# A change to a kernel

A Trainium2 kernel in raw Bass. Each change is traced through the code before it is run; then its result is given, and at the end why.

## The inputs

From the reference program:

~~~python
kernel_name = 'mk_conv_preact_d1_conv_nhwc768_8fdda3'
_drawn_inputs = setup_inputs
def setup_inputs(seed: int = 0):
    np.random.seed(seed)
    _w = jnp.asarray
    def _rec_inputs():
        import jax
        import jax.numpy as jnp
        _gk = jax.random.key(seed)
        x = 7.572e-06 + 1 * jax.random.normal(jax.random.fold_in(_gk, 1), (64, 14, 14, 768), jnp.float32)
        return x
    x = _rec_inputs()
    def _L0_conv_setup():
        import jax, jax.numpy as jnp
        import numpy as np
        B, H, W = (64, 14, 14)
        DIM, NH, LORA = (768, 12, 4)
        HD = DIM // NH
        key = jax.random.key(seed)
        ks = jax.random.split(key, 12)
        s = 0.02
        return {'x': jax.random.normal(ks[0], (B, H, W, DIM), dtype=jnp.float32), 'qkv_w': jax.random.normal(ks[1], (3 * DIM, DIM), dtype=jnp.float32) * s, 'qkv_b': jax.random.normal(ks[2], (3 * DIM,), dtype=jnp.float32) * s, 'proj_w': jax.random.normal(ks[3], (DIM, DIM), dtype=jnp.float32) * s, 'proj_b': jax.random.normal(ks[4], (DIM,), dtype=jnp.float32) * s, 'la_q': jax.random.normal(ks[5], (LORA, DIM), dtype=jnp.float32) * s, 'lb_q': jax.random.normal(ks[6], (DIM, LORA), dtype=jnp.float32) * s, 'la_v': jax.random.normal(ks[7], (LORA, DIM), dtype=jnp.float32) * s, 'lb_v': jax.random.normal(ks[8], (DIM, LORA), dtype=jnp.float32) * s, 'rel_pos_h': jax.random.normal(ks[9], (2 * H - 1, HD), dtype=jnp.float32) * s, 'rel_pos_w': jax.random.normal(ks[10], (2 * W - 1, HD), dtype=jnp.float32) * s}
    _L0_conv_all = _L0_conv_setup()
    _L0_conv_in = {k: v for k, v in _L0_conv_all.items() if k in ('qkv_w', 'qkv_b', 'proj_w', 'proj_b', 'la_q', 'lb_q', 'la_v', 'lb_v', 'rel_pos_h', 'rel_pos_w', )}
    del _L0_conv_all
    return {
        "x": x,
        "L0_conv_qkv_w": _L0_conv_in["qkv_w"],
        "L0_conv_qkv_b": _L0_conv_in["qkv_b"],
        "L0_conv_proj_w": _L0_conv_in["proj_w"],
        "L0_conv_proj_b": _L0_conv_in["proj_b"],
        "L0_conv_la_q": _L0_conv_in["la_q"],
        "L0_conv_lb_q": _L0_conv_in["lb_q"],
        "L0_conv_la_v": _L0_conv_in["la_v"],
        "L0_conv_lb_v": _L0_conv_in["lb_v"],
        "L0_conv_rel_pos_h": _L0_conv_in["rel_pos_h"],
        "L0_conv_rel_pos_w": _L0_conv_in["rel_pos_w"],
    }
def setup_inputs(seed=0):
    import zlib
    import numpy as np
    out = dict(_drawn_inputs(seed))
    spreads = {}
    factors = {'L0_conv_qkv_b': 5.121,
     'L0_conv_proj_b': 2.778,
     'L0_conv_la_q': 8.0,
     'L0_conv_lb_q': 8.0,
     'L0_conv_la_v': 8.0,
     'L0_conv_lb_v': 8.0,
     'L0_conv_rel_pos_h': 8.0,
     'L0_conv_rel_pos_w': 8.0}
    for name, (base, spread) in spreads.items():
        noise = np.random.default_rng([zlib.crc32(name.encode()), seed]).standard_normal(out[name].shape)
        drawn = base * np.exp(spread * noise) if base else spread * noise
        out[name] = jnp.asarray(drawn.astype(out[name].dtype))
    for name, factor in factors.items():
        out[name] = (out[name] * factor).astype(out[name].dtype)
    return out
~~~

## The kernel

This version passes the check below. Parts that the changes do not touch are left out, as marked.

~~~python
from contextlib import ExitStack
import concourse.bass as bass
from concourse import mybir
F32 = mybir.dt.float32
F16 = mybir.dt.float16
U32 = mybir.dt.uint32
ALU = mybir.AluOpType
ACT = mybir.ActivationFunctionType
AX = mybir.AxisListType
RMAX = bass.bass_isa.ReduceOp.max
B, H, W, C = 64, 14, 14, 768
NH, HD = 12, 64
LORA = 4
GROUPS = 32
EPS = 1e-5
PAIRS = B // 2
TOK = H * W
HALF = TOK // 2
NT = 2 * TOK
CT = C // 128
HP = NH // 2
GP = C // GROUPS // CT
SW = H * 2 * HP
RC = 3
RCH = (H + RC - 1) // RC
REL_ONE = 4096.0
REL_EXP = float(8.0 / REL_ONE)
SCALE = HD ** -0.5
PHASE1 = [("Q", 0, 0), ("S", 1, 5, 1), ("T", 1, 5, 0), ("N", 1, 5, 1), ("P", 1, 4, 1),
          ("Q", 0, 1), ("T", 1, 5, 1), ("P", 1, 5, 0), ("Q", 0, 2), ("P", 1, 5, 1),
          ("Q", 0, 3), ("Q", 0, 4), ("Y", 1, 0),
          ("Q", 0, 5), ("Y", 1, 1), ("Z", 1, 0), ("Y", 1, 2), ("Z", 1, 1), ("R", 0, 0), ("Y", 1, 3),
          ("Z", 1, 2), ("R", 0, 1), ("Y", 1, 4), ("Z", 1, 3), ("R", 0, 2), ("R", 0, 3),
          ("Y", 1, 5), ("Z", 1, 4), ("R", 0, 4), ("K", 0, 0), ("Z", 1, 5), ("V", 0, 0), ("S", 0, 0, 0),
          ("N", 0, 0, 0), ("VX", 0, 0)]
NEXT = {1: ([("X", -1, 0)], [("X", -1, 1)]), 2: ([("X", -1, 2)], [("X", -1, 3)]),
        3: ([("X", -1, 4), ("X", -1, 5), ("M", -1, 0)], [("G", -1, 0)]), 4: ([("G", -1, 1)], [("H", -1, 0)]),
        5: ([("H", -1, 1), ("H", -1, 2)], [])}
def phase2():
    out = []
    for hp in range(1, HP):
        h = hp - 1
        middle, end = NEXT[hp]
        out += [("K", 0, hp), ("S", 0, h, 1), ("T", 0, h, 0), ("N", 0, h, 1)]
        if h:
            out.append(("P", 0, h - 1, 1))
        out += [("V", 0, hp)] + middle + [("S", 0, hp, 0), ("T", 0, h, 1), ("N", 0, hp, 0), ("P", 0, h, 0),
                         ("VX", 0, hp)] + end
    return out
MIDDLE = PHASE1 + phase2()
FIRST = [s for s in MIDDLE if s[1] != 1]
LAST = [s for s in MIDDLE if s[1] != -1]
TAIL = [s for s in MIDDLE if s[1] == 1]
LEAD = [s for s in MIDDLE if s[1] == -1]
RING_KINDS = ("Q", "K", "V", "VX", "R", "Y", "Z", "X", "G")
RING_STEPS = [s for s in MIDDLE if s[0] in RING_KINDS]
PER_PAIR = {"Q": 6, "K": 6, "V": 6, "VX": 6, "R": RCH, "Y": 6, "Z": 6, "X": 6, "G": 2}
def ring_bank(step):
    n = RING_STEPS.index(step)
    return (n + (n >= RING_STEPS.index(("Q", 0, 2))) + (n >= RING_STEPS.index(("Q", 0, 4)))) % 3
def ring_before(order, before, n):
    bank = ring_bank(order[n])
    for s in reversed(order[:n]):
        if s[0] in RING_KINDS and ring_bank(s) == bank:
            return s, 0
    for s in reversed(before):
        if s[0] in RING_KINDS and ring_bank(s) == bank:
            return s, 1
    return None, 0
class Turn:
    def __init__(self, q, par, half):
        self.q, self.par, self.half = q, par, half
    def of(self, old):
        if old == 0:
            return self
        if self.par == 0:
            return Turn(self.q - old, 1, self.half - (1 if old == 1 else 0))
        return Turn(self.q - old, 0, self.half + (1 if old == -1 else 0))
def wait(eng, sem, per, q, k):
    if isinstance(q, int):
        if per * q + k > 0:
            eng.wait_ge(sem, per * q + k)
    else:
        eng.wait_ge(sem, q * per + k)
def walk(eng, steps, loop_pairs=PAIRS - 2):
    steps(LEAD, [], Turn(-1, 1, -1))
    steps(FIRST, LEAD, Turn(0, 0, 0))
    with eng.Fori(0, loop_pairs // 2) as it:
        steps(MIDDLE, MIDDLE, Turn(it * 2 + 1, 1, it))
        steps(MIDDLE, MIDDLE, Turn(it * 2 + 2, 0, it + 1))
    n = loop_pairs + 1
    steps(LAST, MIDDLE, Turn(n, n % 2, n // 2))
    steps(TAIL, LAST, Turn(n + 1, (n + 1) % 2, (n + 1) // 2))
def build(nc, x, qkv_w, qkv_b, proj_w, proj_b, la_q, lb_q, la_v, lb_v, rel_h, rel_w, out, pairs=PAIRS):
    V, A, T, G = nc.vector, nc.scalar, nc.tensor, nc.gpsimd
    with ExitStack() as keep:
        def sb(stack, name, shape, dt):
            return stack.enter_context(nc.sbuf_tensor(name, shape, dt))
        w_hi = sb(keep, "w_hi", [128, CT, 4 * C], F16)
        w_lo = sb(keep, "w_lo", [128, CT, 4 * C], F16)
        rt_hi = sb(keep, "rt_hi", [128, 2, H, 64], F16)
        rt_lo = sb(keep, "rt_lo", [128, 2, H, 64], F16)
        k_one = sb(keep, "k_one", [128, 2, 2, NT], F16)
        k_two = sb(keep, "k_two", [128, 2, 2, NT], F16)
        ident = sb(keep, "ident", [128, 128], F32)
        gmean = sb(keep, "gmean", [128, 128], F32)
        bias = sb(keep, "bias", [128, 24], F32)
        pw = sb(keep, "pw", [128, 5], F32)
        inv = sb(keep, "inv", [128, 5], F32)
        exp_scale = sb(keep, "exp_scale", [128, 1], F32)
        neg_scale = sb(keep, "neg_scale", [128, 1], F32)
        rel_scale = sb(keep, "rel_scale", [128, 1], F32)
        rel_hi_scale = sb(keep, "rel_hi_scale", [128, 1], F32)
        y_scale = sb(keep, "y_scale", [128, 1], F32)
        prepare(nc, locals())
        attend(nc, locals(), pairs)
    return nc
def prepare(nc, g):
    V, A, T, G, sb = g["V"], g["A"], g["T"], g["G"], g["sb"]
    w_hi, w_lo, rt_hi, rt_lo, k_one = g["w_hi"], g["w_lo"], g["rt_hi"], g["rt_lo"], g["k_one"]
    ident, gmean, bias, pw, inv = g["ident"], g["gmean"], g["bias"], g["pw"], g["inv"]
    NR = 2 * H - 1
    with ExitStack() as own:
# ... lines 124 to 136 left out
        ring = own.enter_context(nc.psum_tensor("prep_ring", [128, 4, 512], F32))
        lora_ps = own.enter_context(nc.psum_tensor("lora_ps", [128, 4, 512], F32))
        sem = lambda name: own.enter_context(nc.semaphore(name))
# ... lines 140 to 144 left out
        turned, hi_made, lo_made = sem("turned"), sem("hi_made"), sem("lo_made")
# ... lines 146 to 149 left out
        @block.sync
        def _(sp):
            for i, src in enumerate([g["qkv_w"][0:C], g["qkv_w"][C:2 * C], g["qkv_w"][2 * C:3 * C], g["proj_w"]]):
                sp.dma_start(stage[:, CT * i:CT * i + CT, :],
                             src.rearrange("(j p) c -> p j c", p=128)).then_inc(w_in[i], 16)
        @block.scalar
        def _(act):
            act.dma_start(la[:, 0, :], g["la_q"]).then_inc(small_in, 16)
            act.dma_start(la[:, 1, :], g["la_v"]).then_inc(small_in, 16)
            act.dma_start(lbT[:, 0, :], g["lb_q"].rearrange("c r -> r c"),
                          allow_slow_non_contiguous=True).then_inc(small_in, 16)
            act.dma_start(lbT[:, 1, :], g["lb_v"].rearrange("c r -> r c"),
                          allow_slow_non_contiguous=True).then_inc(small_in, 16)
            act.dma_start(bias[:, 0:18], g["qkv_b"].rearrange("(j p) -> p j", p=128),
                          allow_slow_non_contiguous=True).then_inc(small_in, 16)
            act.dma_start(bias[:, 18:24], g["proj_b"].rearrange("(j p) -> p j", p=128),
                          allow_slow_non_contiguous=True).then_inc(small_in, 16)
            for copy in range(2):
                act.dma_start(rel[:, 0, copy, :], g["rel_h"]).then_inc(small_in, 16)
                act.dma_start(rel[:, 1, copy, :], g["rel_w"]).then_inc(small_in, 16)
            act.wait_ge(scaled, 1)
            for n, (grp, t, j0) in enumerate(turns):
                act.wait_ge(turned, n + 1)
                A.activation(w_hi[:, t, 128 * j0:128 * j0 + 384], ring[:, n % 4, 0:384], ACT.Copy,
                             scale=inv[:, grp:grp + 1]).then_inc(hi_made, 1)
            act.wait_ge(rel_ps_done, 1)
            for ax in range(2):
                A.activation(rel16[:, 0, ax, :], lora_ps[:, ax, 0:TOK], ACT.Copy,
                             scale=inv[:, 4:5]).then_inc(rel_hi_made, 1)
        @block.gpsimd
        def _(pool):
            count = [0]
            def step(ins):
                count[0] += 1
                ins.then_inc(pool_step, 1)
                pool.wait_ge(pool_step, count[0])
            step(G.memset(ident[:, :], 0.0))
            step(G.affine_select(out=ident[:, :], in_=ident[:, :], compare_op=ALU.not_equal, fill=1.0, base=0,
                                 pattern=[[-1, 128]], channel_multiplier=1))
            step(G.memset(gmean[:, :], 1.0 / GP))
            view = gmean[:, :].rearrange("p (a b) -> p a b", b=GP)
            step(G.affine_select(out=view, in_=view, compare_op=ALU.is_ge, fill=0.0, base=0,
                                 pattern=[[-GP, 128 // GP], [0, GP]], channel_multiplier=1))
            step(G.affine_select(out=view, in_=view, compare_op=ALU.is_ge, fill=0.0, base=GP - 1,
                                 pattern=[[GP, 128 // GP], [0, GP]], channel_multiplier=-1))
            step(G.memset(pick[:, :, :], 0.0))
            step(G.affine_select(out=pick[:, :, :], in_=pick[:, :, :], compare_op=ALU.not_equal, fill=1.0,
                                 base=1 - H, pattern=[[-1, H], [1, H]], channel_multiplier=1))
            step(G.memset(onehot[:, :], 0.0))
            for quad in range(4):
                view = onehot[:, :].rearrange("p (h w) -> p h w", h=H)
                pattern = [[-1, H], [0, W]] if quad % 2 == 0 else [[0, H], [-1, W]]
                for part in range(2):
                    step(G.affine_select(out=view, in_=view, compare_op=ALU.not_equal, fill=REL_ONE,
                                         base=-(32 * quad + 16 * part), pattern=pattern, channel_multiplier=1))
            step(G.memset(mask[:, :], 0.0))
            for at in range(16, 128, 16):
                step(G.affine_select(out=mask[:, :], in_=mask[:, :], compare_op=ALU.is_ge,
                                     fill=float(at // 16 % 2), base=at - 1, pattern=[[0, 1]],
                                     channel_multiplier=-1))
            G.memset(mx[:, :], 0.0).then_inc(consts_made, 1)
            pool.wait_ge(maxima, 1)
            G.partition_all_reduce(top[:, :], mx[:, :], 128, RMAX).then_inc(reduced, 1)
            pool.wait_ge(reduced, 1)
            for slot in range(2):
                for image in range(2):
                    keys = slice(TOK * image, TOK * image + TOK)
                    step(G.tensor_copy(k_one[64:128, slot, 0, keys], onehot[64:128, :]))
                    step(G.tensor_copy(k_one[0:64, slot, 1, keys], onehot[0:64, :]))
        @block.vector
        def _(dve):
            count = [0]
            def step(ins):
                count[0] += 1
                ins.then_inc(dve_step, 1)
                dve.wait_ge(dve_step, count[0])
            V.memset(expo[:, :], 0x7F800000)
            V.memset(rt_hi[:, :, :, :], 0.0)
            step(V.memset(rt_lo[:, :, :, :], 0.0))
            for n, j in enumerate(lora_tiles):
                dve.wait_ge(w_in[j // CT], 16)
                dve.wait_ge(lora_done, n + 1)
                V.tensor_tensor(stage[:, j, :].rearrange("p (a c) -> p a c", a=2),
                                stage[:, j, :].rearrange("p (a c) -> p a c", a=2),
                                lora_ps[:, 2 * (n % 2):2 * (n % 2) + 2, 0:384], ALU.add).then_inc(merged, 1)
            dve.wait_ge(merged, 12)
            dve.wait_ge(consts_made, 1)
            dve.wait_ge(w_in[1], 16)
            dve.wait_ge(w_in[3], 16)
            dve.wait_ge(small_in, 16 * 10)
            for i in range(4):
                V.tensor_reduce(mx[:, i:i + 1], stage[:, CT * i:CT * i + CT, :], AX.XY, ALU.max,
                                apply_absolute_value=True)
                V.tensor_reduce(bmx[:, i:i + 1], bias[:, CT * i:CT * i + CT], AX.X, ALU.max,
                                apply_absolute_value=True)
            step(V.tensor_reduce(mx[0:NR, 4:5], rel[:, :, 0, :], AX.XY, ALU.max, apply_absolute_value=True))
            step(V.tensor_tensor(mx[:, 0:3], mx[:, 0:3], bmx[:, 0:3], ALU.max))
            V.tensor_scalar(mx[:, :], mx[:, :], 1e-30, None, ALU.max).then_inc(maxima, 1)
            dve.wait_ge(reduced, 1)
            step(V.tensor_tensor(pw[:, :].bitcast(U32), top[:, :].bitcast(U32), expo[:, :], ALU.bitwise_and))
            step(V.tensor_scalar(tmp[:, :], pw[:, 4:5], 0.125, None, ALU.mult))
            step(V.tensor_tensor(pw[:, 1:2], pw[:, 1:2], tmp[:, :], ALU.max))
            step(V.reciprocal(inv[:, :], pw[:, :]))
            for i in range(3):
                step(V.tensor_scalar(bias[:, CT * i:CT * i + CT], bias[:, CT * i:CT * i + CT],
                                     inv[:, i:i + 1], None, ALU.mult))
            step(V.scalar_tensor_tensor(g["exp_scale"][:, :], pw[:, 0:1], SCALE, pw[:, 1:2], ALU.mult, ALU.mult))
            step(V.tensor_scalar(g["neg_scale"][:, :], g["exp_scale"][:, :], -1.0, None, ALU.mult))
            step(V.scalar_tensor_tensor(g["rel_scale"][:, :], pw[:, 4:5], REL_EXP, inv[:, 1:2], ALU.mult, ALU.mult))
            step(V.tensor_tensor(g["rel_hi_scale"][:, :], g["rel_scale"][:, :], mask[:, :], ALU.mult))
            step(V.tensor_tensor(g["y_scale"][:, :], pw[:, 3:4], pw[:, 2:3], ALU.mult))
            V.tensor_copy(tmp[:, :], pw[:, 0:1]).then_inc(scaled, 1)
            for n, (grp, t, j0) in enumerate(turns):
                dve.wait_ge(hi_made, n + 1)
                V.scalar_tensor_tensor(w_lo[:, t, 128 * j0:128 * j0 + 384], ring[:, n % 4, 0:384],
                                       inv[:, grp:grp + 1], w_hi[:, t, 128 * j0:128 * j0 + 384],
                                       ALU.mult, ALU.subtract).then_inc(lo_made, 1)
            for ax in range(2):
                dve.wait_ge(rel_hi_made, ax + 1)
                V.scalar_tensor_tensor(rel16[:, 1, ax, :], lora_ps[:, ax, 0:TOK], inv[:, 4:5],
                                       rel16[:, 0, ax, :], ALU.mult, ALU.subtract).then_inc(rel_lo_made, 1)
            dve.wait_ge(rel_lo_made, 2)
            for part, table in enumerate((rt_hi, rt_lo)):
                for head in range(2):
                    for at in (32 * head, 32 * head + 16):
                        rows = slice(64 * head, 64 * head + 64)
                        V.tensor_copy(table[rows, :, :, at:at + H],
                                      rel16[rows, part, :, :].rearrange("p a (r k) -> p a r k", r=H))
        @block.tensor
        def _(pe):
            pe.wait_ge(small_in, 16 * 10)
            pe.wait_ge(pool_step, 7)
            for n, j in enumerate(lora_tiles):
                if n >= 2:
                    pe.wait_ge(merged, n - 1)
                which, jj = n // CT, n % CT
                for half in range(2):
                    last = T.matmul(lora_ps[:, 2 * (n % 2) + half, 0:384],
                                    lbT[:, which, 128 * jj:128 * jj + 128],
                                    la[:, which, 384 * half:384 * half + 384], start=True, stop=True)
                last.then_inc(lora_done, 1)
            pe.wait_ge(merged, 12)
            for ax in range(2):
                last = T.matmul(lora_ps[:, ax, 0:TOK], rel[:, ax, :, :].rearrange("r c d -> r (c d)"),
                                pick[:, :, :].rearrange("r a b -> r (a b)"), start=True, stop=True)
            last.then_inc(rel_ps_done, 1)
            pe.wait_ge(w_in[1], 16)
            pe.wait_ge(w_in[3], 16)
            for n, (grp, t, j0) in enumerate(turns):
                if n >= 4:
                    pe.wait_ge(lo_made, n - 3)
                for i in range(3):
                    if grp < 3:
                        src = stage[:, j0 + i, :].rearrange("p (a b) -> p b a", b=CT)[:, t, :]
                    else:
                        src = stage[:, j0 + i, 128 * t:128 * t + 128]
                    last = T.transpose(ring[:, n % 4, 128 * i:128 * i + 128], src, ident[:, :])
                last.then_inc(turned, 1)
def attend(nc, g, pairs):
    V, A, T, G, sb = g["V"], g["A"], g["T"], g["G"], g["sb"]
    w_hi, w_lo, rt_hi, rt_lo = g["w_hi"], g["w_lo"], g["rt_hi"], g["rt_lo"]
    k_one, k_two = g["k_one"], g["k_two"]
# ... lines 312 to 316 left out
    with ExitStack() as own:
        S = lambda name, shape, dt: sb(own, name, shape, dt)
        sem = lambda name: own.enter_context(nc.semaphore(name))
# ... lines 320 to 345 left out
        var_eps = S("var_eps", [128, 2], F32)
        rstd = S("rstd", [128, 2], F32)
        minus_half = S("minus_half", [128, 2], F32)
        ring = own.enter_context(nc.psum_tensor("ring", [128, 3, 512], F32))
        score = own.enter_context(nc.psum_tensor("score", [128, 2, 512], F32))
        pT = own.enter_context(nc.psum_tensor("pT", [128, 2, 512], F32))
        o_ps = own.enter_context(nc.psum_tensor("o_ps", [128, 512], F32))
        x_in = [sem("x_in0"), sem("x_in1")]
        y_out = [sem("y_out0"), sem("y_out1")]
        q_copied, rel_copied = sem("q_copied"), sem("rel_copied")
        y_sb_free = sem("y_sb_free")
        done = {k: sem(f"done_{k}") for k in RING_KINDS}
        read = {k: sem(f"read_{k}") for k in RING_KINDS}
        hi_made = {k: sem(f"hi_made_{k}") for k in ("Q", "K", "VX", "R")}
        scores_done, neg_max_made, exps_done, probs_ready = (
            sem("scores_done"), sem("neg_max_made"), sem("exps_done"), sem("probs_ready"))
        pT_done, pT_hi_made, pT_lo_made = sem("pT_done"), sem("pT_hi_made"), sem("pT_lo_made")
        pv_done, o_hi_made, o_lo_made = sem("pv_done"), sem("o_hi_made"), sem("o_lo_made")
        row_max_made, row_inv_made = sem("row_max_made"), sem("row_inv_made")
        minus_half_made = sem("minus_half_made")
        stats_made, dev_made, rstd_made = sem("stats_made"), sem("dev_made"), sem("rstd_made")
        group_in, normed, xn_hi_made, xn_lo_made = sem("group_in"), sem("normed"), sem("xn_hi_made"), sem("xn_lo_made")
        block = own.enter_context(nc.Block())
        @block.sync
        def _(sp):
            def load(turn):
                q = turn.q
                if not (isinstance(q, int) and q < 2):
                    wait(sp, read["Z"], 6, q - 2, 6)
                sp.dma_start(x_sb[:, turn.par], x_rows[q]).then_inc(x_in[turn.par], 16)
            def store(turn, m):
                wait(sp, read["Z"], 6, turn.q, m + 1)
                sp.dma_start(out_rows[turn.q][:, :, 128 * m:128 * m + 128],
                             y_sb[:, m % 2]).then_inc(y_out[m % 2], 16)
            def copy_q_hi(turn):
                wait(sp, hi_made["Q"], 6, turn.q, 6)
                sp.dma_start(q_two[64:128, 0], q_one[0:64, 0]).then_inc(q_copied, 16)
                sp.dma_start(q_two[0:64, 1], q_one[64:128, 1]).then_inc(q_copied, 16)
            def copy_rel(turn):
                wait(sp, read["R"], RCH, turn.q, RCH)
                for head in range(2):
                    for ax in range(2):
                        at = 64 * (1 - head) + 32 * ax
                        sp.dma_start(q_one[at:at + 32, head],
                                     rel_sb[64 * ax + 32 * head:64 * ax + 32 * head + 32]).then_inc(rel_copied, 16)
            def steps(order, before, turn):
                if order not in (LEAD, TAIL):
                    copy_q_hi(turn)
                if order not in (LEAD, FIRST):
                    for m in range(5):
                        store(turn.of(1), m)
                if order not in (LEAD, TAIL):
                    copy_rel(turn)
                if order not in (LEAD, FIRST):
                    store(turn.of(1), 5)
                if order not in (LAST, TAIL):
                    load(turn.of(-1))
                if order is not LEAD and order is not TAIL:
                    if order is not FIRST:
                        for slot in range(2):
                            wait(sp, y_out[slot], 48, turn.q, 0)
                    sp.sem_inc(y_sb_free, 1)
            walk(sp, steps, pairs - 2)
            for slot in range(2):
                sp.wait_ge(y_out[slot], 16 * 3 * pairs)
        @block.tensor
        def _(pe):
            def steps(order, before, turn):
                for n, step in enumerate(order):
                    kind, old, k = step[:3]
                    t = turn.of(old)
                    if kind in RING_KINDS:
                        bank = ring_bank(step)
                        s, ago = ring_before(order, before, n)
                        if s is not None:
                            wait(pe, read[s[0]], PER_PAIR[s[0]], turn.q - ago - s[1], s[2] + 1)
                    if kind in ("Q", "K", "V"):
                        j = CT * "QKV".index(kind) + k
                        for c in range(CT):
                            if kind == "Q" and k == 0 and c % 2 == 0:
                                wait(pe, xn_lo_made, 3, t.q, c // 2 + 1)
                            for part, (w, xx) in enumerate(((w_hi, xn_hi), (w_hi, xn_lo), (w_lo, xn_hi))):
                                last = T.matmul(ring[:, bank, 0:NT], w[:, c, 128 * j:128 * j + 128],
# ... lines 429 to 431 left out
                    elif kind == "VX":
                        wait(pe, read["V"], 6, t.q, k + 1)
                        for i in range(4):
                            last = T.transpose(ring[0:HALF, bank, 128 * i:128 * i + 128],
                                               vT[:, k % 2, HALF * i:HALF * i + HALF], ident[:, :])
                        last.then_inc(done[kind], 1)
                    elif kind == "R":
                        if k == 0:
                            wait(pe, read["Q"], 6, t.q, 6)
                        T.matmul(ring[:, bank, 0:2], w_hi[:, 0, 0:128], w_hi[:, 0, 0:2], start=True, stop=True)
                        for i, row in enumerate(range(RC * k, min(RC * k + RC, H))):
                            for part, (tab, qq) in enumerate(((rt_hi, q_one), (rt_hi, q_two), (rt_lo, q_one))):
                                for ax in range(2):
                                    for head in range(2):
                                        rows = slice(64 * head, 64 * head + 64)
                                        to = slice(64 * ax + 32 * head, 64 * ax + 32 * head + 32)
                                        grid = qq[rows, head].rearrange("p a (b h w) -> p (a b) h w", b=2, h=H)
                                        mov = grid[:, :, row, :] if ax == 0 else grid[:, :, :, row]
                                        last = T.matmul(ring[to, bank, SW * i:SW * i + SW],
                                                        tab[rows, ax, row, 32 * head:32 * head + 32], mov,
                                                        start=(part == 0), stop=(part == 2))
                        last.then_inc(done[kind], 1)
                    elif kind == "S":
                        unit = 2 * k + step[3]
                        if unit == 0:
                            wait(pe, q_copied, 32, t.q, 32)
                            wait(pe, rel_copied, 64, t.q, 64)
                        wait(pe, read["K"], 6, t.q, k + 1)
                        wait(pe, exps_done, 12, t.q, unit)
                        c0 = TOK * step[3]
                        keys = slice(c0, c0 + TOK)
                        for half in range(2):
                            qs = slice(c0 + HALF * half, c0 + HALF * half + HALF)
                            to = slice(TOK * half, TOK * half + TOK)
                            for part, (qq, kk) in enumerate(((q_one, k_one), (q_two, k_two))):
                                for head in range(2):
                                    last = T.matmul(score[0:HALF, head, to], qq[:, head, k, qs],
                                                    kk[:, k % 2, head, keys], start=(part == 0), stop=(part == 1))
                        last.then_inc(scores_done, 1)
                    elif kind == "T":
                        unit = 2 * k + step[3]
                        wait(pe, probs_ready, 12, t.q, unit + 1)
                        wait(pe, pT_lo_made, 12, t.q, unit)
                        for head in range(2):
                            for kh in range(2):
# ... lines 477 to 482 left out
                    elif kind == "P":
                        unit = 2 * k + step[3]
                        wait(pe, pT_lo_made, 12, t.q, unit + 1)
                        wait(pe, read["VX"], 6, t.q, k + 1)
                        if step[3] == 0:
                            wait(pe, o_lo_made, 6, t.q, k)
                        c0 = TOK * step[3]
                        for kh in range(2):
# ... lines 491 to 497 left out
                    elif kind == "Y":
                        if k == 0:
                            wait(pe, o_lo_made, 6, t.q, 6)
                        j = 3 * CT + k
                        for c in range(HP):
# ... lines 503 to 506 left out
                    elif kind == "Z":
                        wait(pe, read["Y"], 6, t.q, k + 1)
                        for i in range(4):
                            last = T.transpose(ring[0:HALF, bank, 128 * i:128 * i + 128],
                                               yT[:, k % 2, HALF * i:HALF * i + HALF], ident[:, :])
                        last.then_inc(done[kind], 1)
                    elif kind == "X":
                        if k == 0:
                            wait(pe, x_in[t.par], 16, t.half, 16)
                        for i in range(4):
                            src = x_sb[:, t.par, i, :].rearrange("p (a b) -> p b a", b=CT)[:, k, :]
                            last = T.transpose(ring[:, bank, HALF * i:HALF * i + HALF], src, ident[0:HALF, 0:HALF])
                        last.then_inc(done[kind], 1)
                    elif kind == "G":
                        wait(pe, group_in, 2, t.q, k + 1)
                        src = mean_var[:, :, 0] if k == 0 else spread[:, :]
                        T.matmul(ring[:, bank, 0:2], gmean[:, :], src, start=True, stop=True).then_inc(done[kind], 1)
            walk(pe, steps, pairs - 2)
        @block.scalar
        def _(act):
            def steps(order, before, turn):
                for step in order:
                    kind, old, k = step[:3]
                    t = turn.of(old)
                    bank = ring_bank(step) if kind in RING_KINDS else 0
                    if kind in ("Q", "K"):
                        wait(act, done[kind], 6, t.q, k + 1)
                        j = CT * "QK".index(kind) + k
                        for head in range(2):
                            rows = slice(64 * head, 64 * head + 64)
                            to = q_one[rows, head, k, :] if kind == "Q" else k_one[rows, k % 2, head, :]
                            last = A.activation(to, ring[rows, bank, 0:NT], ACT.Identity, bias=bias[rows, j:j + 1])
                        last.then_inc(hi_made[kind], 1)
                    elif kind == "V":
                        wait(act, done[kind], 6, t.q, k + 1)
                        A.activation(vT[:, k % 2, :], ring[:, bank, 0:NT], ACT.Copy).then_inc(read["V"], 1)
                    elif kind == "VX":
                        wait(act, done[kind], 6, t.q, k + 1)
                        if not (order is FIRST and k < 2):
                            wait(act, pv_done, 12, t.q, 2 * k - 2)
                        A.activation(v_hi[:, k % 2].rearrange("p a b -> p (a b)"), ring[0:HALF, bank, :],
                                     ACT.Copy).then_inc(hi_made[kind], 1)
                    elif kind == "R":
                        wait(act, done[kind], RCH, t.q, k + 1)
                        wait(act, read["R"], RCH, t.q, max(k - 1, 0))
                        n = SW * min(RC, H - RC * k)
                        A.activation(rel_part[:, k % 2, 0:n], ring[:, bank, 0:n], ACT.Copy,
                                     scale=rel_hi_scale[:, :]).then_inc(hi_made[kind], 1)
                    elif kind == "N":
                        unit = 2 * k + step[3]
                        wait(act, neg_max_made, 12, t.q, unit + 1)
                        for i in range(4):
                            head, half = i // 2, i % 2
                            last = A.activation(prob[:, step[3], head, half, :],
                                                score[0:HALF, head, TOK * half:TOK * half + TOK], ACT.Exp,
                                                bias=neg_max[:, step[3], i:i + 1], scale=exp_scale[0:HALF, :],
                                                accum_out=row_sum[:, step[3], i:i + 1])
                        last.then_inc(exps_done, 1)
                    elif kind == "T":
                        unit = 2 * k + step[3]
                        wait(act, pT_done, 12, t.q, unit + 1)
                        if not (order is FIRST and unit < 2):
                            wait(act, pv_done, 12, t.q, unit - 1)
                        A.activation(pT_hi[:, step[3]], pT[0:HALF, :, 0:2 * TOK], ACT.Copy).then_inc(pT_hi_made, 1)
                    elif kind == "P" and step[3] == 1:
                        wait(act, pv_done, 12, t.q, 2 * k + 2)
                        A.activation(o_hi[:, k, :], o_ps[:, 0:NT], ACT.Identity,
                                     bias=bias[:, 2 * CT + k:2 * CT + k + 1]).then_inc(o_hi_made, 1)
                    elif kind == "Y":
                        wait(act, done[kind], 6, t.q, k + 1)
                        if k >= 2:
                            wait(act, done["Z"], 6, t.q, k - 1)
                        A.activation(yT[:, k % 2, :], ring[:, bank, 0:NT], ACT.Identity,
                                     bias=bias[:, 3 * CT + k:3 * CT + k + 1],
                                     scale=y_scale[:, :]).then_inc(read["Y"], 1)
                    elif kind == "X":
                        wait(act, done[kind], 6, t.q, k + 1)
                        if k == 0:
                            wait(act, xn_lo_made, 3, t.q, 0)
                        A.activation(xT[:, k, :], ring[:, bank, 0:NT], ACT.Copy).then_inc(read["X"], 1)
                    elif kind == "H":
                        wait(act, normed, 3, t.q, k + 1)
                        two = slice(2 * k, 2 * k + 2)
                        A.activation(xn_hi[:, t.par, two], xT[:, two, :], ACT.Copy).then_inc(xn_hi_made, 1)
            walk(act, steps, pairs - 2)
        @block.gpsimd
        def _(pool):
            def steps(order, before, turn):
                for step in order:
                    if step[0] == "G" and step[2] == 1:
                        t = turn.of(step[1])
                        wait(pool, read["G"], 2, t.q, 2)
                        G.tensor_tensor(rstd[:, :], var_eps[:, :], minus_half[:, :], ALU.pow).then_inc(rstd_made, 1)
                    elif step[0] == "H":
                        t = turn.of(step[1])
                        wait(pool, xn_hi_made, 3, t.q, step[2] + 1)
                        two = slice(2 * step[2], 2 * step[2] + 2)
                        G.tensor_tensor(xn_lo[:, t.par, two], xT[:, two, :], xn_hi[:, t.par, two],
                                        ALU.subtract).then_inc(xn_lo_made, 1)
            G.memset(minus_half[:, :], -0.5).then_inc(minus_half_made, 1)
            pool.wait_ge(minus_half_made, 1)
            walk(pool, steps, pairs - 2)
        @block.vector
        def _(dve):
            def steps(order, before, turn):
                for n, step in enumerate(order):
                    kind, old, k = step[:3]
                    t = turn.of(old)
                    bank = ring_bank(step) if kind in RING_KINDS else 0
                    if kind in ("Q", "K"):
                        wait(dve, hi_made[kind], 6, t.q, k + 1)
                        j = CT * "QK".index(kind) + k
                        for head in range(2):
                            rows = slice(64 * head, 64 * head + 64)
                            other = slice(64 - 64 * head, 128 - 64 * head)
                            if kind == "Q":
                                hi, lo = q_one[rows, head, k, :], q_two[rows, head, k, :]
                            else:
                                hi, lo = k_one[rows, k % 2, head, :], k_two[other, k % 2, head, :]
                                V.tensor_copy(k_two[rows, k % 2, head, :], hi)
                            last = V.scalar_tensor_tensor(lo, ring[rows, bank, 0:NT], bias[rows, j:j + 1], hi,
                                                          ALU.add, ALU.subtract)
                        last.then_inc(read[kind], 1)
                    elif kind == "VX":
                        wait(dve, hi_made[kind], 6, t.q, k + 1)
                        V.tensor_tensor(v_lo[:, k % 2].rearrange("p a b -> p (a b)"), ring[0:HALF, bank, :],
                                        v_hi[:, k % 2].rearrange("p a b -> p (a b)"),
                                        ALU.subtract).then_inc(read[kind], 1)
                    elif kind == "R":
                        wait(dve, hi_made[kind], RCH, t.q, k + 1)
                        n_rows = min(RC, H - RC * k)
                        for ax in range(2):
# ... lines 639 to 650 left out
                    elif kind == "S":
                        unit = 2 * k + step[3]
                        wait(dve, scores_done, 12, t.q, unit + 1)
                        V.tensor_reduce(row_max[:, step[3], :],
                                        score[0:HALF, :, 0:2 * TOK].rearrange("p a (b k) -> p a b k", b=2),
                                        AX.X, ALU.max).then_inc(row_max_made, 1)
                        wait(dve, row_max_made, 12, t.q, unit + 1)
                        V.tensor_scalar(neg_max[:, step[3], :], row_max[:, step[3], :], neg_scale[0:HALF, :], None,
                                        ALU.mult).then_inc(neg_max_made, 1)
                    elif kind == "N":
                        unit = 2 * k + step[3]
                        wait(dve, exps_done, 12, t.q, unit + 1)
                        V.reciprocal(row_inv[:, step[3], :], row_sum[:, step[3], :]).then_inc(row_inv_made, 1)
                        wait(dve, row_inv_made, 12, t.q, unit + 1)
                        for i in range(4):
                            pr = prob[:, step[3], i // 2, i % 2, :]
                            last = V.tensor_scalar(pr, pr, row_inv[:, step[3], i:i + 1], None, ALU.mult)
                        last.then_inc(probs_ready, 1)
                    elif kind == "T":
                        unit = 2 * k + step[3]
                        wait(dve, pT_hi_made, 12, t.q, unit + 1)
                        V.tensor_tensor(pT_lo[:, step[3]], pT[0:HALF, :, 0:2 * TOK], pT_hi[:, step[3]],
                                        ALU.subtract).then_inc(pT_lo_made, 1)
# ... lines 674 to 697 left out
                        V.tensor_copy(mean[:, :], ring[:, bank, 0:2]).then_inc(read["G"], 1)
# ... lines 699 to 706 left out
                        V.tensor_scalar(var_eps[:, :], ring[:, bank, 0:2], EPS, None, ALU.add).then_inc(read["G"], 1)
                    elif kind == "H":
                        if k == 0:
                            wait(dve, rstd_made, 1, t.q, 1)
                        for image in range(2):
                            part = xT[:, 2 * k:2 * k + 2, TOK * image:TOK * image + TOK]
                            last = V.tensor_scalar(part, part, mean[:, image:image + 1], rstd[:, image:image + 1],
                                                   ALU.subtract, ALU.mult)
                        last.then_inc(normed, 1)
            walk(dve, steps, pairs - 2)
_INS = ["x", "L0_conv_qkv_w", "L0_conv_qkv_b", "L0_conv_proj_w", "L0_conv_proj_b", "L0_conv_la_q",
        "L0_conv_lb_q", "L0_conv_la_v", "L0_conv_lb_v", "L0_conv_rel_pos_h", "L0_conv_rel_pos_w"]
def kernel(**inputs):
    import numpy as np
    import concourse.bacc as bacc
    from concourse.bass_utils import run_bass_kernel_spmd
    nc = bacc.Bacc("TRN2", target_bir_lowering=False, num_devices=1)
    arrays, args = {}, []
    for name in _INS:
        a = np.ascontiguousarray(inputs[name])
        arrays[f"in_{name}"] = a
        args.append(nc.dram_tensor(f"in_{name}", a.shape, mybir.dt.from_np(a.dtype), kind="ExternalInput").ap())
    args.append(nc.dram_tensor("out_0", (B, H, W, C), F32, kind="ExternalOutput").ap())
    build(nc, *args)
    r = run_bass_kernel_spmd(nc, [arrays], core_ids=[0])
    return r.results[0]["out_0"]
~~~

## The check

Each version is built for the chip and then run in the instruction-level simulator with its race detector on. The run must end, and the outputs must be finite and agree with the reference within bounds. A version can fail by a data race, a semaphore race, a deadlock, NaN or inf, wrong values, a read of memory that it has not written, or a refusal by the build. The simulator fills memory that was never written with NaN and refuses most reads of bytes that still belong to an earlier tile.

## Change 1, to the kernel above

~~~diff
--- before.py
+++ after.py
@@ -27,31 +27,44 @@
 REL_EXP = float(8.0 / REL_ONE)
 SCALE = HD ** -0.5
 PHASE1 = [("Q", 0, 0), ("S", 1, 5, 1), ("T", 1, 5, 0), ("N", 1, 5, 1), ("P", 1, 4, 1),
-          ("Q", 0, 1), ("T", 1, 5, 1), ("P", 1, 5, 0), ("Q", 0, 2), ("P", 1, 5, 1),
-          ("Q", 0, 3), ("Q", 0, 4), ("Y", 1, 0),
-          ("Q", 0, 5), ("Y", 1, 1), ("Z", 1, 0), ("Y", 1, 2), ("Z", 1, 1), ("R", 0, 0), ("Y", 1, 3),
-          ("Z", 1, 2), ("R", 0, 1), ("Y", 1, 4), ("Z", 1, 3), ("R", 0, 2), ("R", 0, 3),
-          ("Y", 1, 5), ("Z", 1, 4), ("R", 0, 4), ("K", 0, 0), ("Z", 1, 5), ("V", 0, 0), ("S", 0, 0, 0),
-          ("N", 0, 0, 0), ("VX", 0, 0)]
-NEXT = {1: ([("X", -1, 0)], [("X", -1, 1)]), 2: ([("X", -1, 2)], [("X", -1, 3)]),
-        3: ([("X", -1, 4), ("X", -1, 5), ("M", -1, 0)], [("G", -1, 0)]), 4: ([("G", -1, 1)], [("H", -1, 0)]),
-        5: ([("H", -1, 1), ("H", -1, 2)], [])}
-def phase2():
+          ("Q", 0, 1), ("Q", 0, 2), ("P", 1, 5, 0), ("T", 1, 5, 1), ("Q", 0, 3), ("P", 1, 5, 1), ("Q", 0, 4),
+          ("Q", 0, 5), ("Y", 1, 0), ("R", 0, 0), ("Y", 1, 1), ("Z", 1, 0), ("R", 0, 1),
+          ("Y", 1, 2), ("Z", 1, 1), ("R", 0, 2), ("Y", 1, 3), ("Z", 1, 2), ("R", 0, 3), ("R", 0, 4),
+          ("K", 0, 0), ("Z", 1, 3), ("Y", 1, 4), ("Z", 1, 4), ("Y", 1, 5),
+          ("S", 0, 0, 0), ("N", 0, 0, 0), ("V", 0, 0), ("Z", 1, 5), ("VX", 0, 0)]
+NEXT = {
+    "pe": [("", "X0 X1", "", "X2"),
+            ("", "X3 X4", "", "X5"),
+            ("", "G0", "", "G1"),
+            ("", "", "", ""),
+            ("", "", "", "")],
+    "act": [("", "X0 X1", "", "X2"),
+            ("", "X3 X4", "", "X5"),
+            ("", "", "", "G1"),
+            ("", "H0", "", ""),
+            ("H1", "H2", "", "")],
+    "dve": [("", "", "X0 X1", "X2"),
+            ("", "", "X3 X4", "X5 M0"),
+            ("", "G0", "", "G1"),
+            ("H0", "", "H1", ""),
+            ("H2", "", "", "")],
+}
+def phase2(engine):
     out = []
     for hp in range(1, HP):
         h = hp - 1
-        middle, end = NEXT[hp]
-        out += [("K", 0, hp), ("S", 0, h, 1), ("T", 0, h, 0), ("N", 0, h, 1)]
+        next_pair = [[(s[0], -1, int(s[1])) for s in part.split()] for part in NEXT[engine][h]]
+        big, scores = ("K", 0, hp), ("S", 0, h, 1)
+        out += [scores, big] if engine == "dve" else [big, scores]
+        out += [("T", 0, h, 0), ("N", 0, h, 1)] + next_pair[0]
         if h:
             out.append(("P", 0, h - 1, 1))
-        out += [("V", 0, hp)] + middle + [("S", 0, hp, 0), ("T", 0, h, 1), ("N", 0, hp, 0), ("P", 0, h, 0),
-                         ("VX", 0, hp)] + end
+        out += [("V", 0, hp)] + next_pair[1] + [("S", 0, hp, 0), ("T", 0, h, 1), ("N", 0, hp, 0)] + next_pair[2]
+        out += [("P", 0, h, 0), ("VX", 0, hp)] + next_pair[3]
     return out
-MIDDLE = PHASE1 + phase2()
-FIRST = [s for s in MIDDLE if s[1] != 1]
-LAST = [s for s in MIDDLE if s[1] != -1]
-TAIL = [s for s in MIDDLE if s[1] == 1]
-LEAD = [s for s in MIDDLE if s[1] == -1]
+MIDDLE = PHASE1 + phase2("pe")
+ACT_ORDER = PHASE1 + phase2("act")
+DVE_ORDER = [PHASE1[1], PHASE1[0]] + PHASE1[2:] + phase2("dve")
 RING_KINDS = ("Q", "K", "V", "VX", "R", "Y", "Z", "X", "G")
 RING_STEPS = [s for s in MIDDLE if s[0] in RING_KINDS]
 PER_PAIR = {"Q": 6, "K": 6, "V": 6, "VX": 6, "R": RCH, "Y": 6, "Z": 6, "X": 6, "G": 2}
@@ -82,15 +95,19 @@
             eng.wait_ge(sem, per * q + k)
     else:
         eng.wait_ge(sem, q * per + k)
-def walk(eng, steps, loop_pairs=PAIRS - 2):
-    steps(LEAD, [], Turn(-1, 1, -1))
-    steps(FIRST, LEAD, Turn(0, 0, 0))
+def walk(eng, steps, middle, loop_pairs):
+    first = [s for s in middle if s[1] != 1]
+    last = [s for s in middle if s[1] != -1]
+    lead = [s for s in middle if s[1] == -1]
+    tail = [s for s in middle if s[1] == 1]
+    steps("lead", lead, [], Turn(-1, 1, -1))
+    steps("first", first, lead, Turn(0, 0, 0))
     with eng.Fori(0, loop_pairs // 2) as it:
-        steps(MIDDLE, MIDDLE, Turn(it * 2 + 1, 1, it))
-        steps(MIDDLE, MIDDLE, Turn(it * 2 + 2, 0, it + 1))
+        steps("loop", middle, middle, Turn(it * 2 + 1, 1, it))
+        steps("loop", middle, middle, Turn(it * 2 + 2, 0, it + 1))
     n = loop_pairs + 1
-    steps(LAST, MIDDLE, Turn(n, n % 2, n // 2))
-    steps(TAIL, LAST, Turn(n + 1, (n + 1) % 2, (n + 1) // 2))
+    steps("last", last, middle, Turn(n, n % 2, n // 2))
+    steps("tail", tail, last, Turn(n + 1, (n + 1) % 2, (n + 1) // 2))
 def build(nc, x, qkv_w, qkv_b, proj_w, proj_b, la_q, lb_q, la_v, lb_v, rel_h, rel_w, out, pairs=PAIRS):
     V, A, T, G = nc.vector, nc.scalar, nc.tensor, nc.gpsimd
     with ExitStack() as keep:
@@ -352,7 +369,7 @@
         o_ps = own.enter_context(nc.psum_tensor("o_ps", [128, 512], F32))
         x_in = [sem("x_in0"), sem("x_in1")]
         y_out = [sem("y_out0"), sem("y_out1")]
-        q_copied, rel_copied = sem("q_copied"), sem("rel_copied")
+        q_copied, rel_copied, k_copied = sem("q_copied"), sem("rel_copied"), sem("k_copied")
         y_sb_free = sem("y_sb_free")
         done = {k: sem(f"done_{k}") for k in RING_KINDS}
         read = {k: sem(f"read_{k}") for k in RING_KINDS}
@@ -388,29 +405,38 @@
                         at = 64 * (1 - head) + 32 * ax
                         sp.dma_start(q_one[at:at + 32, head],
                                      rel_sb[64 * ax + 32 * head:64 * ax + 32 * head + 32]).then_inc(rel_copied, 16)
-            def steps(order, before, turn):
-                if order not in (LEAD, TAIL):
+            def copy_k_hi(turn, k):
+                wait(sp, hi_made["K"], 6, turn.q, k + 1)
+                for head in range(2):
+                    rows = slice(64 * head, 64 * head + 64)
+                    sp.dma_start(k_two[rows, k % 2, head], k_one[rows, k % 2, head]).then_inc(k_copied, 16)
+            def steps(phase, order, before, turn):
+                if phase not in ("lead", "tail"):
                     copy_q_hi(turn)
-                if order not in (LEAD, FIRST):
-                    for m in range(5):
+                if phase not in ("lead", "first"):
+                    for m in range(3):
                         store(turn.of(1), m)
-                if order not in (LEAD, TAIL):
+                if phase not in ("lead", "tail"):
                     copy_rel(turn)
-                if order not in (LEAD, FIRST):
-                    store(turn.of(1), 5)
-                if order not in (LAST, TAIL):
+                    copy_k_hi(turn, 0)
+                if phase not in ("lead", "first"):
+                    for m in range(3, 6):
+                        store(turn.of(1), m)
+                if phase not in ("last", "tail"):
                     load(turn.of(-1))
-                if order is not LEAD and order is not TAIL:
-                    if order is not FIRST:
+                if phase not in ("lead", "tail"):
+                    if phase != "first":
                         for slot in range(2):
                             wait(sp, y_out[slot], 48, turn.q, 0)
                     sp.sem_inc(y_sb_free, 1)
-            walk(sp, steps, pairs - 2)
+                    for k in range(1, HP):
+                        copy_k_hi(turn, k)
+            walk(sp, steps, MIDDLE, pairs - 2)
             for slot in range(2):
                 sp.wait_ge(y_out[slot], 16 * 3 * pairs)
         @block.tensor
         def _(pe):
-            def steps(order, before, turn):
+            def steps(phase, order, before, turn):
                 for n, step in enumerate(order):
                     kind, old, k = step[:3]
                     t = turn.of(old)
@@ -457,6 +483,7 @@
                             wait(pe, q_copied, 32, t.q, 32)
                             wait(pe, rel_copied, 64, t.q, 64)
                         wait(pe, read["K"], 6, t.q, k + 1)
+                        wait(pe, k_copied, 192, t.q, 32 * k + 32)
                         wait(pe, exps_done, 12, t.q, unit)
                         c0 = TOK * step[3]
                         keys = slice(c0, c0 + TOK)
@@ -521,10 +548,10 @@
                         wait(pe, group_in, 2, t.q, k + 1)
                         src = mean_var[:, :, 0] if k == 0 else spread[:, :]
                         T.matmul(ring[:, bank, 0:2], gmean[:, :], src, start=True, stop=True).then_inc(done[kind], 1)
-            walk(pe, steps, pairs - 2)
+            walk(pe, steps, MIDDLE, pairs - 2)
         @block.scalar
         def _(act):
-            def steps(order, before, turn):
+            def steps(phase, order, before, turn):
                 for step in order:
                     kind, old, k = step[:3]
                     t = turn.of(old)
@@ -542,7 +569,7 @@
                         A.activation(vT[:, k % 2, :], ring[:, bank, 0:NT], ACT.Copy).then_inc(read["V"], 1)
                     elif kind == "VX":
                         wait(act, done[kind], 6, t.q, k + 1)
-                        if not (order is FIRST and k < 2):
+                        if not (phase == "first" and k < 2):
                             wait(act, pv_done, 12, t.q, 2 * k - 2)
                         A.activation(v_hi[:, k % 2].rearrange("p a b -> p (a b)"), ring[0:HALF, bank, :],
                                      ACT.Copy).then_inc(hi_made[kind], 1)
@@ -565,7 +592,7 @@
                     elif kind == "T":
                         unit = 2 * k + step[3]
                         wait(act, pT_done, 12, t.q, unit + 1)
-                        if not (order is FIRST and unit < 2):
+                        if not (phase == "first" and unit < 2):
                             wait(act, pv_done, 12, t.q, unit - 1)
                         A.activation(pT_hi[:, step[3]], pT[0:HALF, :, 0:2 * TOK], ACT.Copy).then_inc(pT_hi_made, 1)
                     elif kind == "P" and step[3] == 1:
@@ -588,10 +615,10 @@
                         wait(act, normed, 3, t.q, k + 1)
                         two = slice(2 * k, 2 * k + 2)
                         A.activation(xn_hi[:, t.par, two], xT[:, two, :], ACT.Copy).then_inc(xn_hi_made, 1)
-            walk(act, steps, pairs - 2)
+            walk(act, steps, ACT_ORDER, pairs - 2)
         @block.gpsimd
         def _(pool):
-            def steps(order, before, turn):
+            def steps(phase, order, before, turn):
                 for step in order:
                     if step[0] == "G" and step[2] == 1:
                         t = turn.of(step[1])
@@ -605,10 +632,10 @@
                                         ALU.subtract).then_inc(xn_lo_made, 1)
             G.memset(minus_half[:, :], -0.5).then_inc(minus_half_made, 1)
             pool.wait_ge(minus_half_made, 1)
-            walk(pool, steps, pairs - 2)
+            walk(pool, steps, ACT_ORDER, pairs - 2)
         @block.vector
         def _(dve):
-            def steps(order, before, turn):
+            def steps(phase, order, before, turn):
                 for n, step in enumerate(order):
                     kind, old, k = step[:3]
                     t = turn.of(old)
@@ -623,7 +650,6 @@
                                 hi, lo = q_one[rows, head, k, :], q_two[rows, head, k, :]
                             else:
                                 hi, lo = k_one[rows, k % 2, head, :], k_two[other, k % 2, head, :]
-                                V.tensor_copy(k_two[rows, k % 2, head, :], hi)
                             last = V.scalar_tensor_tensor(lo, ring[rows, bank, 0:NT], bias[rows, j:j + 1], hi,
                                                           ALU.add, ALU.subtract)
                         last.then_inc(read[kind], 1)
@@ -713,7 +739,7 @@
                             last = V.tensor_scalar(part, part, mean[:, image:image + 1], rstd[:, image:image + 1],
                                                    ALU.subtract, ALU.mult)
                         last.then_inc(normed, 1)
-            walk(dve, steps, pairs - 2)
+            walk(dve, steps, DVE_ORDER, pairs - 2)
 _INS = ["x", "L0_conv_qkv_w", "L0_conv_qkv_b", "L0_conv_proj_w", "L0_conv_proj_b", "L0_conv_la_q",
         "L0_conv_lb_q", "L0_conv_la_v", "L0_conv_lb_v", "L0_conv_rel_pos_h", "L0_conv_rel_pos_w"]
 def kernel(**inputs):
~~~

### Trace

1. Hunks in order.
- `PHASE1` is reordered. `NEXT` and `phase2(engine)` give one step list each for PE, ACT (also Pool) and DVE. DVE takes S before Q0 and S before K.
- `walk` filters each engine's own list and passes a phase string. `LEAD`, `FIRST`, `LAST` and `TAIL` disappear.
- `k_copied` is a new semaphore.
- SP gains `copy_k_hi`, and its stores are split 3 + 3.
- PE S adds `wait(pe, k_copied, 192, t.q, 32 * k + 32)`.
- DVE K loses the copy into `k_two[rows, k % 2, head]`.

2. Do all engines still agree on ring banks? `ring_bank` uses `RING_STEPS` from `MIDDLE`, the PE list, and every tuple of a kind in `RING_KINDS` on ACT or DVE also occurs there. `MIDDLE` has 6·4 (Q, K, V, VX) + 5 R + 18 (Y, Z, X) + 2 G = 49 ring steps, plus 2 skips, making 51, a multiple of 3.
- Phase 1: Q0 0, Q1 1, Q2 0, Q3 1, Q4 0, Q5 1, Y0 2, R0 0, Y1 1, Z0 2, R1 0, Y2 1, Z1 2, R2 0, Y3 1, Z2 2, R3 0, R4 1, K0 2, Z3 0, Y4 1, Z4 2, Y5 0, V0 1, Z5 2, VX0 0.
- Phase 2: K1 1, V1 2, X0 0, X1 1, VX1 2, X2 0, K2 1, V2 2, X3 0, X4 1, VX2 2, X5 0, K3 1, V3 2, G0 0, VX3 1, G1 2, K4 0, V4 1, VX4 2, K5 0, V5 1, VX5 2.
`ring_before` finds each bank's previous user in PE order and waits on `read`. The wait value rests on per-kind order, which every list keeps.

3. Can phase 1 block?
- PE Q0 needs K5's read, from the previous pair. DVE begins with S(5,1); its `scores_done` comes from PE S(5,1), which needs exps 11 and not Q0's read.
- Q2 needs Q0's read, which DVE gives just after S.
- PE P(5,0) now precedes T(5,1). It wants `pT_lo_made` 11, from T(5,0), and `o_lo_made` 5, from P(4,1). Both are earlier on every list.
- ACT T(5,1) wants `pv_done` 10, which is P(4,1).
- Q3 needs Q1's read, behind DVE N(5,1). That needs ACT N(5,1), which sits before ACT Q1.
- Y0 needs VX5's read and `o_lo_made` 6, both from earlier steps.
- ACT Y4 wants Z2 done and ACT Y5 wants Z3 done. PE issues both before the respective Y.

4. SP order in a middle turn is q copies, stores 0 to 2, rel copies, K0 copy, stores 3 to 5, load, `y_out` waits, `y_sb_free`, K1 to K5 copies. Could a store now sit behind something that needs it? `y_sb` has two slots, so Z4 would need store 2 and Z5 store 3. K0 needs bank 2 from Z2, hence at most store 0, issued earlier. R0 to R4 need no later store. K0's hi part then releases the K0 copy and store 3 before Z5 is needed. S(0,0) waits for rel and K0 copies; neither depends on S. The DVE lines of Z are left out, so its exact waits are unseen; the two-slot dependence closes.

5. The load of pair q+1 waits `read["Z"]` of pair q-1. Z5 of that pair is in phase 1 of turn q, while X0 on PE comes after V1. K1's copy is behind the load and the `y_out` waits, whose stores are issued already. PE X0 and X1 precede S(1,0), which wants `k_copied` 64. Nothing X needs lies behind K1's copy, so this order is free of a cycle.

6. `k_two` contents: DMA fills `k_two[rows, k % 2, head]` from `k_one[rows, k % 2, head]`; DVE fills `k_two[other, k % 2, head, :]`. Head 0 gets partitions 0 to 63 by DMA and 64 to 127 by DVE; head 1 the reverse. Every byte S reads is written, with the same value that `V.tensor_copy` gave. Both operands take their partitions from dim 0 alone and their last dim is contiguous, so the DMA pattern is legal.

7. Is the DMA write ordered after old readers? Copy k waits `hi_made["K"]` k+1, which follows `done["K"]` k+1. PE issued K(k) after S(k-2,1), for K2 after S(0,1) and for K0 after the previous S(4,1); K1 also follows the previous S(5,1). The Trainium skill's TensorE page says matmuls complete in program order, so done K(k) covers them.

8. Is the DMA read of `k_one` ordered before ACT's next write of that slot? ACT K(k+2) waits done K(k+2). PE issues that after S(k,0), which passed on `k_copied` 32k+32. Across pairs, K0 follows S(4,·) and K1 follows S(5,·). Closed.

9. Can different DMAs meet the `k_copied` wait? The skill's DMA page warns that increments of two in-flight DMAs can fill one count. Pair k+1 of copies waits for K(k+1), issued by PE after S(k,0) has passed the full 192q+32k+32. So at S(k,0) only the two copies it needs are outstanding, and the threshold needs all 32. S(k,1) repeats a value already met. Six tiles give 192 per pair. The tail's S(5,1) asks 192·31+192 = 6144, the total issued.

10. Phase 2, h = 0. PE: K1, S(0,1), T(0,0), V1, X0, X1, S(1,0), T(0,1), P(0,0), VX1, X2. X0 needs VX0's read; X1 needs K1's, given by DVE after S(0,1). S(1,0) wants exps 2, and ACT N(0,1) precedes its V1 and X steps. DVE handles X0 and X1 after N(1,0), off PE's path, as ACT increments `read["X"]`. P(h,0) wants `pT_lo_made` 2h+1 and VX(h) read; both hold.

11. Statistics: DVE M0 is after X5 in h = 1, PE G0 in h = 2, DVE G0 in the same place, then PE G1 and DVE G1 at its end. Pool walks `ACT_ORDER`, which keeps G1 and all H. K4 on bank 0 needs G0's read and VX4 on bank 2 needs G1's; both are earlier on DVE. DVE H0 after N(3,1) wants `rstd_made`; Pool gives it on G1's read. ACT H0 lies after V4, H1 and H2 in h = 4, each behind its DVE counterpart. The left-out X, M and G lines are taken as keyed by kind and k.

12. Softmax reuse under the new lists: on DVE S(u) still follows N(u-2), so `row_sum` and `neg_max` slots are free. On PE T(u-2) precedes S(u), including T(5,1) before S(0,1), so ACT's write to `prob` is ordered. ACT VX(k) wants `pv_done` 2k-2, P(k-2,1), which PE issues before VX(k).

13. Q of the new pair: ACT Q0 writes `q_one` chunk 0 while S(5,1) reads chunk 5; Q5 is done only after S(5,1). The q DMA waits all six. Lead and first: each engine filters its own list, X0 to X5, G, H keep their order, and `phase == "first"` matches the old identity test.

14. Weighing: no cycle, unordered pair or unwritten byte found. The riskiest new access is the DMA pair between `k_one` and `k_two`, closed by `wait(pe, k_copied, 192, t.q, 32 * k + 32)` together with PE's placing of K(k+2) after S(k,0). The remaining doubt is the left-out DVE lines. A pass is expected.

Verdict before the run: it passes the check (chance of passing: 84 in 100).

### Result

The version passed the check.

## Why change 1 passed

A near version deadlocked:

~~~text
DeadlockException: Deadlock detected!
simulate(): machine quiescent with 70 timeline(s) still parked — deadlock:
  core 0 I-1044: parked on SemWait { wait: SyncWait { sync_type: semaphore, id: 168, ant_name: Some("xn_lo_made"), wait_mode: sem_ge_imm, wait_value: Some(1), wait_reg: None }, receive_overhead_ns: 29 }
  core 0 I-1063: parked on Devic
~~~

From that version to this one:

~~~diff
--- before.py
+++ after.py
@@ -28,10 +28,9 @@
 SCALE = HD ** -0.5
 PHASE1 = [("Q", 0, 0), ("S", 1, 5, 1), ("T", 1, 5, 0), ("N", 1, 5, 1), ("P", 1, 4, 1),
-          ("Q", 0, 1), ("T", 1, 5, 1), ("P", 1, 5, 0), ("Q", 0, 2), ("P", 1, 5, 1),
-          ("Q", 0, 3), ("Q", 0, 4), ("Y", 1, 0),
-          ("Q", 0, 5), ("Y", 1, 1), ("Z", 1, 0), ("Y", 1, 2), ("Z", 1, 1), ("R", 0, 0), ("Y", 1, 3),
-          ("Z", 1, 2), ("R", 0, 1), ("Y", 1, 4), ("Z", 1, 3), ("R", 0, 2), ("R", 0, 3),
-          ("Y", 1, 5), ("Z", 1, 4), ("R", 0, 4), ("K", 0, 0), ("Z", 1, 5), ("V", 0, 0), ("S", 0, 0, 0),
-          ("N", 0, 0, 0), ("VX", 0, 0)]
+          ("Q", 0, 1), ("Q", 0, 2), ("P", 1, 5, 0), ("T", 1, 5, 1), ("Q", 0, 3), ("P", 1, 5, 1), ("Q", 0, 4),
+          ("Q", 0, 5), ("Y", 1, 0), ("R", 0, 0), ("Y", 1, 1), ("Z", 1, 0), ("R", 0, 1),
+          ("Y", 1, 2), ("Z", 1, 1), ("R", 0, 2), ("Y", 1, 3), ("Z", 1, 2), ("R", 0, 3), ("R", 0, 4),
+          ("K", 0, 0), ("Z", 1, 3), ("Y", 1, 4), ("Z", 1, 4), ("Y", 1, 5),
+          ("S", 0, 0, 0), ("N", 0, 0, 0), ("V", 0, 0), ("Z", 1, 5), ("VX", 0, 0)]
 NEXT = {
     "pe": [("", "X0 X1", "", "X2"),
@@ -42,12 +41,12 @@
     "act": [("", "X0 X1", "", "X2"),
             ("", "X3 X4", "", "X5"),
-            ("", "", "", ""),
-            ("", "", "H0", ""),
-            ("H1", "", "", "H2")],
-    "dve": [("", "", "X0 X1", ""),
-            ("X2", "", "X3 X4", "X5 M0"),
+            ("", "", "", "G1"),
+            ("", "H0", "", ""),
+            ("H1", "H2", "", "")],
+    "dve": [("", "", "X0 X1", "X2"),
+            ("", "", "X3 X4", "X5 M0"),
             ("", "G0", "", "G1"),
-            ("", "", "H0 H1", ""),
-            ("", "", "H2", "")],
+            ("H0", "", "H1", ""),
+            ("H2", "", "", "")],
 }
 def phase2(engine):
@@ -416,5 +415,5 @@
                     copy_q_hi(turn)
                 if phase not in ("lead", "first"):
-                    for m in range(5):
+                    for m in range(3):
                         store(turn.of(1), m)
                 if phase not in ("lead", "tail"):
@@ -422,5 +421,6 @@
                     copy_k_hi(turn, 0)
                 if phase not in ("lead", "first"):
-                    store(turn.of(1), 5)
+                    for m in range(3, 6):
+                        store(turn.of(1), m)
                 if phase not in ("last", "tail"):
                     load(turn.of(-1))
~~~

The weak spot is Pool. It has no step list of its own: `walk(pool, steps, ACT_ORDER, pairs - 2)` reuses ACT's, and ACT has no branch for G. An entry useless to ACT is therefore Pool's only cue to run `G.tensor_tensor(rstd[:, :], var_eps[:, :], minus_half[:, :], ALU.pow)` and raise `rstd_made`. The line that holds it is the third row of `"act"`, `("", "", "", "G1")`.

The near version has `("", "", "", "")` there, so `rstd_made` is never raised. DVE H0 waits at `wait(dve, rstd_made, 1, t.q, 1)`, `normed` stays 0, ACT H0 makes no `xn_hi_made`, and Pool H0 makes no `xn_lo_made`. PE's first Q0 asks for 3·0 + 1 = 1. The message shows `xn_lo_made` with `wait_value: Some(1)`. PE's Q0 at q = 0, c = 0 is the only printed wait with that value; ACT's X0 asks for 0 or for multiples of 3. The chain follows from the code, and the rule is that a wait needs an increment some engine really issues.

With G1 present, Pool waits for two `read["G"]`, which DVE gives in h = 2. DVE's H0 comes in h = 3 and ACT's after V4, so no cycle forms.

The trace in hindsight. The forecast was right. Step 11 decided it: "Pool walks `ACT_ORDER`, which keeps G1 and all H" names the entry that the near version lacks: its list keeps all H but not G1. It is stated in one clause, while the last step ranks the `k_copied` DMA as the riskiest access. Recounted: 49 ring steps plus 2 skips make 51, the bank list holds, 32·5 + 32 = 192, and 192·31 + 192 = 6144. Step 4 rested on the left-out Z lines of DVE, and step 11 on the left-out X, M and G lines. The result settles both doubts for the simulator; no chip run is shown.

To carry over. When one shared step list is split per engine, check for each engine that walks a borrowed list that every step it acts on is still there, even where the list's owner has no branch for that step.
